# A change to a kernel

A Trainium2 kernel in Tile. Each change is traced through the code before it is run; then its result is given, and at the end why.

## The inputs

From the reference program:

~~~python
kernel_name = 'mk_adj_seq_d2_adj_512_3ed22e'
def setup_inputs(seed: int = 0):
    np.random.seed(seed)
    _w = jnp.asarray
    def _rec_inputs():
        import jax
        import jax.numpy as jnp
        _gk = jax.random.key(seed)
        x = 7.22e-05 + 1 * jax.random.normal(jax.random.fold_in(_gk, 1), (64, 256, 512), jnp.float32)
        _a = jax.random.bernoulli(jax.random.fold_in(_gk, 2), 0.03125, (64, 256, 256))
        _a = jnp.logical_or(_a, jnp.swapaxes(_a, -1, -2))
        _a = jnp.logical_or(_a, jnp.eye(256, dtype=bool))
        _af = _a.astype(jnp.float32)
        adj = _af
        return x, adj
    x, adj = _rec_inputs()
    def _L0_gnn_setup():
        import jax, jax.numpy as jnp
        import numpy as np
        BS, N, H = (8, 2048, 512)
        NEG_INF = -1000000000.0
        LEAKY_SLOPE = 0.01
        key = jax.random.key(seed)
        ks = jax.random.split(key, 8)
        feats = jax.random.normal(ks[0], (BS, N, H), dtype=jnp.float32)
        adj = jax.random.randint(ks[1], (BS, N, N), 0, 2).astype(jnp.float32)
        adj = jnp.maximum(adj, jnp.eye(N, dtype=jnp.float32)[None])
        s = 1.0 / np.sqrt(H)
        return {'feats': feats, 'adj_mat': adj, 'fc_w': jax.random.normal(ks[2], (H, H), dtype=jnp.float32) * s, 'fc_b': jax.random.normal(ks[3], (H,), dtype=jnp.float32) * s, 'q_w': jax.random.normal(ks[4], (1, H), dtype=jnp.float32) * s, 'q_b': jax.random.normal(ks[5], (1,), dtype=jnp.float32) * s, 'k_w': jax.random.normal(ks[6], (1, H), dtype=jnp.float32) * s, 'k_b': jax.random.normal(ks[7], (1,), dtype=jnp.float32) * s}
    _L0_gnn_all = _L0_gnn_setup()
    _L0_gnn_in = {k: v for k, v in _L0_gnn_all.items() if k in ('fc_w', 'fc_b', 'q_w', 'q_b', 'k_w', 'k_b', )}
    del _L0_gnn_all
    def _L1_gnn_setup():
        import jax, jax.numpy as jnp
        import numpy as np
        NUM_HEADS = 8
        EPS = 1e-09
        key = jax.random.key(seed)
        ks = jax.random.split(key, 8)
        B, N, D = (2, 2048, 512)
        s = 1.0 / np.sqrt(D)
        x = jax.random.normal(ks[0], (B, N, D), dtype=jnp.float32)
        adjacency = jax.random.uniform(ks[1], (B, N, N), dtype=jnp.float32)
        W_q = jax.random.normal(ks[2], (D, D), dtype=jnp.float32) * s
        W_k = jax.random.normal(ks[3], (D, D), dtype=jnp.float32) * s
        W_v = jax.random.normal(ks[4], (D, D), dtype=jnp.float32) * s
        b_q = jnp.zeros((D,), jnp.float32)
        b_k = jnp.zeros((D,), jnp.float32)
        b_v = jnp.zeros((D,), jnp.float32)
        w_g = jax.random.normal(ks[5], (2 * D,), dtype=jnp.float32) * (1.0 / np.sqrt(2 * D))
        b_g = jnp.zeros((), jnp.float32)
        return {'x': x, 'adjacency': adjacency, 'W_q': W_q, 'b_q': b_q, 'W_k': W_k, 'b_k': b_k, 'W_v': W_v, 'b_v': b_v, 'w_g': w_g, 'b_g': b_g}
    _L1_gnn_all = _L1_gnn_setup()
    _L1_gnn_in = {k: v for k, v in _L1_gnn_all.items() if k in ('W_q', 'b_q', 'W_k', 'b_k', 'W_v', 'b_v', 'w_g', 'b_g', )}
    del _L1_gnn_all
    return {
        "x": x,
        "adj": adj,
        "L0_gnn_fc_w": _L0_gnn_in["fc_w"],
        "L0_gnn_fc_b": _L0_gnn_in["fc_b"],
        "L0_gnn_q_w": _L0_gnn_in["q_w"],
        "L0_gnn_q_b": _L0_gnn_in["q_b"],
        "L0_gnn_k_w": _L0_gnn_in["k_w"],
        "L0_gnn_k_b": _L0_gnn_in["k_b"],
        "L1_gnn_W_q": _L1_gnn_in["W_q"],
        "L1_gnn_b_q": _L1_gnn_in["b_q"],
        "L1_gnn_W_k": _L1_gnn_in["W_k"],
        "L1_gnn_b_k": _L1_gnn_in["b_k"],
        "L1_gnn_W_v": _L1_gnn_in["W_v"],
        "L1_gnn_b_v": _L1_gnn_in["b_v"],
        "L1_gnn_w_g": _L1_gnn_in["w_g"],
        "L1_gnn_b_g": _L1_gnn_in["b_g"],
    }
~~~

## The kernel

This version passes the check below. Parts that the changes do not touch are left out, as marked.

~~~python
from contextlib import ExitStack
import concourse.bass as bass
import concourse.tile as tile
from concourse import act_sets
from concourse import mybir
from concourse.bass import ts
from concourse.masks import make_identity
from concourse._compat import with_exitstack
F32 = mybir.dt.float32
I32 = mybir.dt.int32
AF = mybir.ActivationFunctionType
ALU = mybir.AluOpType
AX = mybir.AxisListType
ENGINES = {getattr(mybir.EngineType, e) for e in ("PE", "DVE", "Activation", "Pool", "SP")}
P = 128
# ... lines 16 to 38 left out
):
    nc = tc.nc
    NB, N, D = x.shape
    NH = 8
    HD = D // NH
    B = 32
    RS = P // 4
    NC = D // P
    TPG = N // P
    GP = 2
    T = GP * TPG
    TOK = GP * N
    NG = NB // GP
    SCALE = 1.0 / HD**0.5
    HALF = D // 2
# ... lines 54 to 57 left out
    both = [i for i, a in enumerate(act_sets.SETS) if a.name == "natural_log_exp_and_others"]
# ... lines 59 to 69 left out
    def column(src, tag, pool=const, q=nc.sync):
        t = pool.tile([P, NC], F32, tag=tag, name=tag)
        q.dma_start(t, src.rearrange("(c p) -> p c", p=P))
        return t
    def row(src, tag, pool=const):
        n = src.shape[0]
        t = pool.tile([P, n], F32, tag=tag, name=tag)
        nc.sync.dma_start(t, src.unsqueeze(0).to_broadcast([P, n]))
        return t
    def weights(src, tag, pool):
        t = pool.tile([P, NC, D], F32, tag=tag, name=tag)
        nc.sync.dma_start(t, src.rearrange("(c p) d -> p c d", p=P))
        return t
    def transposed_weights(w, pool, take, copy):
        t = pool.tile([P, NC, D], F32, tag="fcT", name="fcT")
        for hc in range(NC):
# ... lines 86 to 88 left out
            copy(t[:, hc, :], pt)
        return t
    wk_row = const.tile([P, D], F32, tag="wk_row", name="wk_row")
    wq_row = const.tile([P, D], F32, tag="wq_row", name="wq_row")
    kqc = const.tile([P, 1], F32, tag="kqc", name="kqc")
    NR, NCHECK = 6, 3
    recip0 = const.tile([P, NG, T], F32, tag="recip0", name="recip0")
    recip1 = const.tile([P, NR, GP, NC, N // B], F32, tag="recip1", name="recip1")
    def fast():
        main = ExitStack()
        with main:
            one = main.enter_context(tc.tile_pool(name="one", bufs=1))
            wts = main.enter_context(tc.tile_pool(name="wts", bufs=1))
            two = main.enter_context(tc.tile_pool(name="two", bufs=2))
# ... lines 103 to 120 left out
            def load_adj(g):
                a_sb = one.tile([P, TPG, GP * N // B, B], F32, tag="adj", name=f"adj_{g}")
                src = af[ts(g, TOK), :].rearrange(
                    "(b r) (j q c) -> q r j b c", r=B, q=P // B, c=B
                )
                for q in range(P // B):
                    nc.sync.dma_start(a_sb[q * B : (q + 1) * B], src[q])
                return a_sb
            def load_x(g):
                x_sb = one.tile([P, T, D], F32, tag="x", name=f"x_{g}")
# ... lines 131 to 141 left out
            fc_nat = one.tile([P, T, D], F32, tag="xT", name="fc_nat")
# ... lines 143 to 149 left out
            rows_0 = rows_of_chunks([q_w[0], k_w[0], fc_b], "rows_0", "oTs")
            x_0 = load_x(0)
# ... lines 152 to 154 left out
            adj_0 = load_adj(0)
# ... lines 156 to 159 left out
            def columns(rows, cols, name):
                n = rows.shape[0]
# ... lines 162 to 167 left out
            wgc_row = row(w_g[D : 2 * D], "wgc_row")
            def rows_of_x():
# ... lines 170 to 175 left out
                rows = one.tile([2, D], F32, tag="junk", name="rows_qk_sb")
                nc.scalar.copy(rows, pr)
                return rows
            def spread_rows(rows):
                for n, dst in enumerate((wq_row, wk_row)):
# ... lines 181 to 185 left out
                    nc.scalar.copy(dst, pt)
            def constant():
                both = two.tile([P, NC], F32, tag="c", name="qk_col")
                part = two.tile([P, 2, T], F32, tag="part", name="qk_fcb")
                nc.vector.tensor_tensor(both, qw_col, kw_col, ALU.add)
                nc.vector.tensor_tensor(both, both, fcb_col, ALU.mult)
                nc.vector.tensor_reduce(part[:, 0, 0:1], both, AX.X, ALU.add)
                pk = bank("pk", False)
                nc.tensor.matmul(
                    pk[:, 0:1], lhsT=part[:, 0, 0:1].to_broadcast([P, P]), rhs=ones[:, 0, 0:1],
                    start=True, stop=True,
                )
                return lambda: nc.vector.scalar_tensor_tensor(
                    kqc, pk[:, 0:1], qb, kb, ALU.add, ALU.add
                )
            def constants_of_projections():
                pc = bank("pc", False)[:, 0:HALF]
                for c in range(NC):
                    for n, (w, o) in enumerate(((wq_sb, 0), (wq_sb, 1), (wv_sb, 0), (wv_sb, 1))):
                        nc.tensor.matmul(
                            pc[ts(n, RS), :], lhsT=fcb_col[:, c : c + 1].to_broadcast([P, RS]),
                            rhs=w[:, c, o * HALF : (o + 1) * HALF],
# ... lines 208 to 210 left out
                rows = two.tile([P, HALF], F32, tag="xt", name="pc_rows")
                nc.scalar.copy(rows, pc)
# ... lines 213 to 222 left out
            def block(w, r, c):
                return w[:, 2 * r : 2 * r + 2, c * HALF : (c + 1) * HALF]
            def blocks_of_weights(w, name):
                a11, a12, a21, a22 = (block(w, f, o) for o, f in ((0, 0), (0, 1), (1, 0), (1, 1)))
                s = wts.tile([P, 3, 2, HALF], F32, tag=f"{name}_s", name=f"{name}_s")
                a_w[name] = {1: a11, 2: a12, 3: s[:, 2], 4: a22, 5: a21, 6: s[:, 0], 7: s[:, 1]}
                return [
                    lambda: nc.vector.tensor_tensor(s[:, 1], a11, a21, ALU.subtract),
                    lambda: nc.vector.tensor_tensor(a21, a21, a22, ALU.add),
# ... lines 232 to 243 stand in the diff
                    return b.rearrange("p (a n m) -> p a n m", a=P // B, m=B)
                def by_chunks(b):
                    return b.rearrange("p (t c n) -> p c t n", t=TPG, c=2)
                def place(b):
                    return b.rearrange("p (n a m) -> p a n m", a=P // B, m=B)
                b11, b12, b21, b22 = (xp[:, f, k] for f, k in ((0, 0), (0, 1), (1, 0), (1, 1)))
                s = one.tile([P, 4, TPG * HALF], F32, tag="tb", name=name)
                given = [by_pieces(b) for b in (b11, b12, b21, b22)]
                t = [place(s[:, n]) for n in range(4)]
                sums = ((given[1], given[0]), (given[3], t[0]), (given[3], given[1]), (given[2], t[1]))
                xc = one.tile([P, 3, TPG * HALF], F32, tag="xT", name=f"{name}_c")
                def issue(n):
                    nc.vector.tensor_tensor(t[n], *sums[n], ALU.subtract)
                def copy(n):
                    nc.scalar.copy(place(xc[:, n]), (given[0], given[2], given[3])[n])
# ... lines 259 to 261 left out
                for n, b in ((1, b11), (2, b21), (3, b22)):
                    blocks[n] = moving(b)
                copies = blocks | {n + 1: by_chunks(xc[:, n]) for n in range(3)}
                return blocks, copies, issue, copy
            class Product:
# ... lines 267 to 269 left out
                def add(self, n, dst, start):
                    a, b = a_w[self.a][n], self.b[n]
                    l, r = (b, a) if self.rows else (a, b)
                    for m in range(2):
                        for k in range(2):
                            o, lk, rk = dst[:, m], l[:, k], r[:, k]
                            if len(rk.shape) == 3:
                                o = o.rearrange("p (t n) -> p t n", t=TPG)
                            elif len(rk.shape) == 4:
                                o = o.rearrange("p (t a m) -> p t a m", t=TPG, m=B)
                            nc.tensor.matmul(
                                o, lhsT=lk[:, ts(m, P)] if len(lk.shape) == 2 else lk[:, m], rhs=rk,
                                start=(start and m == 0 and k == 0), stop=(m == 1 and k == 1),
                                skip_group_check=True,
                            )
                def fresh(self, n):
# ... lines 286 to 292 stand in the diff
                    for m in range(2):
                        nc.scalar.activation(
                            dst[:, m], src[:, m], AF.Identity,
                            bias=self.bias[:, 2 * o + m : 2 * o + m + 1],
                        )
                def keep(self, src, o, n):
                    s = four.tile([P, 2, HALF], F32, tag="s", name=f"{self.name}_s{n}")
# ... lines 300 to 306 stand in the diff
                    if not self.onto:
                        self.s1 = self.keep(self.r, 0, 1)
                        return
                    self.r1 = whole_bank(f"{self.name}_2").rearrange("p (m k) -> p m k", m=2)
                    nc.scalar.copy(self.r1, self.r)
                def p2(self):
# ... lines 313 to 316 left out
                def sum_00(self):
# ... lines 318 to 321 left out
                def p6(self):
                    self.add(6, self.r, False)
                    self.s2 = self.keep(self.r, 1, 2)
                def p7(self):
                    self.r2 = self.fresh(7)
                def p5(self):
                    self.add(5, self.r, False)
                    self.s4 = self.keep(self.r, 1, 4)
                def sum_11(self):
                    self.sum(1, 1, self.r2, self.s4)
                def p3(self):
                    self.add(3, self.r, False)
                    self.read(self.out(0, 1), self.r, 0)
                def p4(self):
                    self.add(4, self.r2, False)
                def sum_10(self):
                    self.sum(1, 0, self.r2, self.s2)
            class Mixed(Product):
                def __init__(self, name, a, b, out, r):
                    super().__init__(name, a, b, out, True)
                    self.recip = r
                def keep(self, src, o, n):
# ... lines 344 to 350 stand in the diff
                    return s
                def sum(self, o, k, src, s):
# ... lines 353 to 359 stand in the diff
                    self.r1 = whole_bank(f"{self.name}_2").rearrange("p (m k) -> p m k", m=2)
                    nc.scalar.copy(self.r1, self.r)
                def p2(self):
                    self.add(2, self.r1, False)
                def sum_00(self):
                    self.sum(0, 0, self.r1, self.out(0, 0))
                def p3(self):
                    self.r3 = self.fresh(3)
                def sum_01(self):
                    self.sum(0, 1, self.r3, self.out(0, 1))
            class Mix:
                def __init__(self, name, a, b, out):
                    self.name, self.a, self.b, self.out = name, a, b, out
                def add(self, n, dst, start):
                    for g in range(GP):
                        for m in range(2):
                            nc.tensor.matmul(
                                dst[:, g, m], lhsT=self.a[n][:, g, ts(m, P)], rhs=self.b[n][:, g],
                                start=(start and g == 0 and m == 0), stop=(g == GP - 1 and m == 1),
                                skip_group_check=True,
                            )
                def fresh(self, n):
                    dst = bank(f"{self.name}_{n}").rearrange("p (g m k) -> p g m k", g=GP, m=2)
                    self.add(n, dst, True)
                    return dst
                def keep(self, src, n):
                    s = four.tile([P, GP, 2, N // 2], F32, tag="s", name=f"{self.name}_s{n}")
                    nc.scalar.copy(s, src)
                    return s
                def sum(self, o, k, src, s):
                    nc.vector.tensor_tensor(self.out(o, k), src, s, ALU.add)
                def p1(self):
                    self.r = self.fresh(1)
                def keep_1(self):
                    self.s1 = self.keep(self.r, 1)
                def p7(self):
                    self.r2 = self.fresh(7)
                def keep_7(self):
                    self.s7 = self.keep(self.r2, 7)
                def p6(self):
                    self.add(6, self.r, False)
                def keep_2(self):
                    self.s2 = self.keep(self.r, 2)
                def p2(self):
                    self.r1 = self.fresh(2)
                def sum_00(self):
                    self.sum(0, 0, self.r1, self.s1)
                def p5(self):
                    self.add(5, self.r, False)
                def sum_11(self):
                    self.sum(1, 1, self.r, self.s7)
                def p4(self):
                    self.add(4, self.r2, False)
                def sum_10(self):
                    self.sum(1, 0, self.r2, self.s2)
                def p3(self):
                    self.add(3, self.r, False)
                def read_3(self):
                    nc.scalar.copy(self.out(0, 1), self.r)
            def dot_rows(src, w_row, init, dst, name):
                junk = one.tile([P, D], F32, tag="junk", name=name)
                nc.vector.tensor_tensor_reduce(
                    out=junk, in0=src, in1=w_row, scale=1.0, scalar=init,
                    op0=ALU.mult, op1=ALU.add, accum_out=dst,
                )
            v_all = one.tile([P, T, D], F32, tag="v", name="v")
# ... lines 426 to 428 left out
            class Group:
# ... lines 430 to 434 left out
                def load_adj(self):
                    self.a = load_adj(self.g)
                def load_x(self):
                    self.x = load_x(self.g)
                def dot_k(self, t):
# ... lines 440 to 443 left out
                def dot_q(self, t):
# ... lines 445 to 447 left out
                def adjt(self, mask=False):
                    g = self.g
                    self.am = two.tile([P, TPG, GP, N], F32, tag="am", name=f"am_{g}")
                    self.e0 = one.tile([P, TPG, GP, N], F32, tag="e0", name=f"e0_{g}")
# ... lines 452 to 454 left out
                    if mask:
                        nc.vector.tensor_scalar(e0, am, 1.0, 1e9, ALU.subtract, ALU.mult)
                def mask(self):
# ... lines 458 to 461 left out
                def add_eps(self):
                    am = self.am.rearrange("p j g i -> p (j g i)")
                    nc.scalar.activation(am, am, AF.Identity, bias=eps)
                def queries(self):
# ... lines 466 to 472 left out
                    nc.scalar.copy(self.qrow, pt)
                def turn_q(self):
                    self.qt = two.tile([P, B], F32, tag="qt", name=f"qt_{self.g}")
                    nc.vector.transpose(self.qt, self.q)
                def spread(self):
# ... lines 478 to 484 left out
                def weights(self, jc):
                    for gr in range(GP):
                        self.logits(jc, gr)
                    self.leaky(jc)
                def logits(self, jc, gr):
# ... lines 490 to 494 left out
                def leaky(self, jc):
# ... lines 496 to 498 left out
                def turn_0(self):
# ... lines 500 to 507 left out
                def part_0(self):
                    nc.vector.tensor_reduce(
                        self.parts_all[:, ALL - TOK // B : ALL],
                        self.es0t.rearrange("p (m c) -> p m c", c=B), AX.X, ALU.add,
                    )
                def recip(self):
# ... lines 514 to 524 left out
                    for q in range(P // B):
                        rows = slice(q * B, (q + 1) * B)
                        nc.scalar.copy(
# ... lines 528 to 530 left out
                def sums(self):
# ... lines 532 to 539 left out
                    self.sms = one.tile([P, P], F32, tag="oTs", name=f"sms_{self.g}")
                    nc.scalar.copy(self.sms, sm)
# ... lines 542 to 547 left out
                def begin_mix(self):
                    g, half = self.g, N // 2
                    self.yT = one.tile([P, NC, TOK], F32, tag="xT", name=f"yT_{g}")
                    self.xs = one.tile([P, 4, GP, HALF], F32, tag="tb", name=f"xs_{g}")
                    self.et = one.tile([P, 3, GP, half], F32, tag="oTs", name=f"et_{g}")
# ... lines 553 to 560 left out
                    es0 = self.es0.rearrange("p (g i n) -> p i g n", g=GP, n=half)
                    xs, et = self.xs, self.et
                    self.sums_x = (
                        (xs[:, 0], self.xb21, self.xb22, ALU.subtract),
                        (xs[:, 1], self.xb11, xs[:, 0], ALU.subtract),
                        (xs[:, 2], self.xb21, self.xb11, ALU.subtract),
                        (xs[:, 3], self.xb12, xs[:, 1], ALU.subtract),
                    )
                    self.sums_e = (
                        (et[:, 0], self.eb12, self.eb11, ALU.subtract),
                        (et[:, 1], self.eb22, et[:, 0], ALU.add),
                        (et[:, 2], self.eb21, et[:, 1], ALU.subtract),
# ... lines 573 to 579 left out
                    yT = self.yT.rearrange("p (f m) (g k n) -> p f k g m n", f=2, g=GP, n=half)
                    self.y = Mix(f"y_{g}", a, b, lambda o, k: yT[:, o, k])
                def sum_x(self, n):
                    dst, l, r, op = self.sums_x[n]
                    nc.gpsimd.tensor_tensor(dst, l, r, op)
                def sum_e(self, n):
                    dst, l, r, op = self.sums_e[n]
                    nc.vector.tensor_tensor(dst, l, r, op)
# ... lines 588 to 598 stand in the diff
                    fp = v_all
                    for t in range(T):
                        pt = bank(f"xTp_{g}_{t}", False)
                        for c in range(NC):
                            nc.tensor.transpose(pt[:, ts(c, P)], self.x[:, t, ts(c, P)], ident)
                        nc.vector.tensor_copy(
                            xT[:, :, ts(t, P)], pt.rearrange("p (c n) -> p c n", c=NC)
# ... lines 606 to 608 left out
                    fcT = transposed_weights(fc_nat, wts, lambda name: bank(name, False), nc.scalar.copy)
                    for t in range(T):
                        self.dot_q(t)
                    def product(t):
                        pp = bank(f"fp_{g}_{t}")
                        for c in range(NC):
                            nc.tensor.matmul(
                                pp, lhsT=xT[:, c, ts(t, P)], rhs=fcT[:, c, :],
                                start=(c == 0), stop=(c == NC - 1),
                            )
                        nc.scalar.copy(fp[:, t, :], pp)
# ... lines 620 to 622 left out
                    for t in range(T):
                        self.dot_k(t)
                    self.adjt(True)
# ... lines 626 to 628 left out
                    self.add_eps()
# ... lines 630 to 634 left out
                    self.sums()
# ... lines 636 to 639 left out
                    self.begin()
                    sums = blocks_of_weights(wv_sb, "v") + blocks_of_weights(fcT, "fc")
                    for t in range(T):
# ... lines 643 to 649 left out
                        for issue in sums[2 * t : 2 * t + 2]:
# ... lines 651 to 655 left out
                        if t > 0:
                            self.x1t(t - 1)
                    self.x1t(T - 1)
# ... lines 659 to 667 stand in the diff
                    self.c = two.tile([P, T], F32, tag="c", name=f"c_{g}")
                    self.qT = one.tile([P, NC, TOK], F32, tag="qT", name=f"qT_{g}")
                    self.kT = one.tile([P, NC, TOK], F32, tag="kT", name=f"kT_{g}")
                    self.v = v_all
                    b, c, self.xsum, self.copy = blocks_of_x1(self.x1T, f"t1b_{g}")
                    self.pv = Product(f"pv_{g}", "v", c, to_v, True, onto=g > 0)
# ... lines 674 to 680 stand in the diff
                    )
                    self.xt = xt
                def put(self, o, k):
                    d = drams.tile([P, TPG * HALF], F32, tag="x1", name=f"xd_{self.g}_{o}{k}")
                    nc.sync.dma_start(d, self.xt)
                    self.d[o, k] = d
                def fetch(self, o, k):
                    src = self.d[o, k].rearrange("(a r) (q n) -> q r a n", r=B, q=P // B)
                    dst = self.x1T[:, o, k].rearrange("(q r) (a n) -> q r a n", r=B, a=P // B)
                    for q in range(P // B):
                        nc.sync.dma_start(dst[q], src[q])
                def x1t(self, t):
                    pt = bank(f"x1Tp_{self.g}_{t}", False)
# ... lines 694 to 704 stand in the diff
                    dot_rows(
                        self.x[:, t, :], wgc_row, 0.0, self.c[:, t : t + 1], f"jc_{self.g}_{t}"
                    )
                def residual(self, gr):
                    tag = ("oTs", "adj")[gr]
                    self.xv = one.tile([P, NC, N], F32, tag=tag, name=f"xv_{self.g}_{gr}")
# ... lines 711 to 719 stand in the diff
                def turn_residual(self, gr):
                    if gr == 0:
                        self.xb = {}
                    pool, tag = (one, "x") if self.g == NG - 1 and gr == 1 else (two, "xb")
                    self.xb[gr] = pool.tile([P, NC * N], F32, tag=tag, name=f"xb_{self.g}_{gr}")
                    nc.vector.transpose(self.xb[gr], self.xv.rearrange("p c i -> p (c i)"))
                def scores(self, u):
                    g, (gr, hg) = self.g, divmod(u, 2)
                    for jc in range(TPG):
# ... lines 729 to 733 left out
                        for pr in range(2):
                            for par in range(2):
                                rows = slice(par * HD, (par + 1) * HD)
                                nc.tensor.matmul(
                                    sc[par][:, pr, :],
                                    lhsT=self.kT[rows, 2 * hg + pr, ts(t, P)],
# ... lines 740 to 745 left out
                def exp(self, u, jc):
# ... lines 747 to 754 left out
                def factor(self, u, jc):
# ... lines 756 to 759 left out
                    )
                def both(self, u):
                    self.esum[u] = one.tile([P, 2, 2, N], F32, tag="es", name=f"es_{self.g}_{u}")
# ... lines 763 to 769 stand in the diff
                        oT = po.rearrange("p (r i) -> p r i", r=2)
                        for pr in range(2):
                            for jc in range(TPG):
                                for par in range(2):
# ... lines 774 to 782 left out
                        nc.scalar.copy(self.oTs[gr][:, hg, :], po)
                def est(self, u):
# ... lines 785 to 788 left out
                    tag = "adj" if u == 3 else "e0"
                    self.turned = one.tile([P, NC * N], F32, tag=tag, name=f"est_{g}_{u}")
                    nc.vector.transpose(self.turned, self.esum[u].rearrange("p a b i -> p (a b i)"))
                def part_of(self, u):
                    nc.vector.tensor_reduce(
                        self.part[:, u % 2, :], self.turned.rearrange("p (m c) -> p m c", c=B),
                        AX.X, ALU.add,
                    )
                def totals_0(self):
# ... lines 798 to 805 left out
                def ratios_0(self):
                    self.rs = recip1[:, (self.g + 1) % NR, 0]
                    nc.vector.reciprocal(self.rs.rearrange("p m b -> p (m b)"), self.tot)
                def totals(self, gr):
# ... lines 810 to 815 left out
                def ratios(self, gr):
                    self.rs = recip1[:, (self.g + 1) % NR, gr]
                    sums = self.all_sums.rearrange("p (a b m) -> p b a m", a=2, b=2)
                    for par in range(2):
                        rows = slice(par * HD, (par + 1) * HD)
                        nc.vector.reciprocal(
                            self.rs[rows].rearrange("p (a n) b -> p a (n b)", a=2), sums[rows, par]
                        )
                def sums_of_e(self, gr):
# ... lines 825 to 836 left out
                    nc.scalar.copy(self.sms1[gr], sm)
                def turn(self, gr):
                    g = self.g
                    self.osb[gr] = one.tile([P, NC * N], F32, tag="osb", name=f"osb_{g}_{gr}")
                    nc.vector.transpose(self.osb[gr], self.oTs[gr].rearrange("p a i -> p (a i)"))
                def ratios_r(self, gr):
# ... lines 843 to 853 left out
                def divide(self, gr):
# ... lines 855 to 862 left out
                def complete(self, gr):
                    nc.vector.tensor_tensor(self.xb[gr], self.osb[gr], self.xb[gr], ALU.add)
                    self.osb[gr] = self.xb[gr]
                def ratios_t(self, gr):
                    self.st = one.tile([P, N], F32, tag="es", name=f"st_{self.g}_{gr}")
                    nc.vector.transpose(self.st, self.sms1[gr])
                def finish(self, gr, hg):
# ... lines 870 to 877 left out
                    nc.vector.transpose(o, self.oTs[gr][:, hg, :])
# ... lines 879 to 882 left out
                    if hg == 1:
                        self.store(gr, gr == 0)
                def store(self, gr, last=False):
                    queues = 2 * (nc.sync, nc.scalar) if last else 4 * (nc.sync,)
                    dst = of[ts(self.g * GP + gr, N), :].rearrange(
                        "(b r) (n q c) -> q r n b c", r=B, q=P // B, c=B
                    )
                    src = self.osb[gr].rearrange("p (n b c) -> p n b c", n=NC, c=B)
                    for q in range(P // B):
                        queues[q].dma_start(dst[q], src[q * B : (q + 1) * B])
            def in_range(lo, hi, name):
                n0, n1 = (hi - lo) * T, (hi - lo) * GP * NC * N // B
                ok = one.tile([P, n0 + n1], F32, tag="junk", name=f"ok_{name}")
                for src, a, b in ((recip0[:, lo:hi].rearrange("p g t -> p (g t)"), 0, n0),
                                  (recip1[:, (lo + 1) % NR : (lo + 1) % NR + hi - lo].rearrange(
                                      "p g a h b -> p (g a h b)"), n0, n0 + n1)):
                    nc.vector.tensor_scalar(ok[:, a:b], src, R_LOW, None, ALU.is_ge)
                    nc.vector.scalar_tensor_tensor(
                        ok[:, a:b], src, R_HIGH, ok[:, a:b], ALU.is_le, ALU.mult
                    )
                okp = const.tile([P, 1], F32, tag=f"okp_{name}", name=f"okp_{name}")
                nc.vector.tensor_reduce(okp, ok, AX.X, ALU.min)
# ... lines 905 to 907 left out
            FIRST = """
                F.features_first
                F.pq.p1 F.pq.keep_1 F.copy:0 F.pk.p1 F.pk.keep_1 F.pv.p1 F.pv.keep_1 F.keys:2 F.keys:3
                F.xsum:0 F.keys:0 F.xsum:1 F.keys:1 X.load_x X.load_adj F.xsum:2 F.pq.p6
                F.pq.p7 F.pq.p2 F.pq.sum_00 F.xsum:3 X.dot_q:0 X.dot_q:1
                F.pq.p5 F.pk.p6 F.pq.sum_11 F.pq.p3 X.dot_q:2 X.dot_q:3 X.turn_q X.spread
                F.pq.p4 F.pq.sum_10 F.copy:1 F.copy:2 X.adjt X.dot_k:0 X.dot_k:1
                F.pk.p7 F.pk.p5 F.pk.sum_11 F.residual:0 X.dot_k:2 F.pk.p2 F.pk.sum_00 X.dot_k:3
                F.turn_residual:0 F.pk.p3 F.pk.p4 F.pk.sum_10 X.mask X.add_eps
                F.pv.p6 F.pv.p7 X.logits:0:0 X.logits:0:1 X.logits:1:0 X.leaky:0 X.logits:1:1
# ... lines 918 to 935 stand in the diff
            def turn_checked():
                checked["row"] = bank("pok", False)[0:1, 0:P]
                nc.tensor.transpose(checked["row"], checked["all"], ident)
            def flag_ready():
                oks = one.tile([1, 2], F32, tag="oks", name="oks")
                nc.vector.tensor_reduce(oks[:, 0:1], checked["row"], AX.X, ALU.min)
                nc.vector.tensor_copy(flag, oks[:, 0:1])
            checked = {}
            def step(d, a, f, n, own):
                f.older = d
                groups = {"D": d, "A": a, "F": f, "X": n}
                pieces = (FIRST if a is None else STEP).split()
                if n is None:
                    pieces = pieces[: pieces.index("F.pk.p4") + 1] + LAST.split()
# ... lines 950 to 961 left out
            with tc.manual_schedule(engines=ENGINES):
# ... lines 963 to 971 left out
                for g in range(NG):
                    n = Group(g + 1) if g + 1 < NG else None
                    def check():
                        if d is not None and d.g % NCHECK == 1:
                            in_range(max(d.g + 1 - NCHECK, 0), d.g + 1, f"{d.g}")
                    own = {
                        "check": check, "check_ranges": check_ranges, "turn_checked": turn_checked,
                        "flag_ready": flag_ready,
# ... lines 980 to 982 left out
    def general(pool):
        w = dict(
            fcb_row=row(fc_b, "fcb_row", pool), bv_row=row(b_v, "bv_row", pool),
            wga_row=row(w_g[0:D], "wga_row", pool), wgc_row=row(w_g[D : 2 * D], "gwgc_row", pool),
# ... lines 987 to 998 left out
        with tc.For_i(0, NG, 1) as g, ExitStack() as stack:
            one = stack.enter_context(tc.tile_pool(name="gone", bufs=1))
# ... lines 1001 to 1005 left out
            def tile_of(shape, name):
                return one.tile([P, *shape], F32, tag=name, name=name)
            tok = bass.ds(g * TOK, TOK)
            x_sb = tile_of([T, D], "gx")
# ... lines 1010 to 1012 left out
            def transposed(src, name):
                dst = tile_of([NC, TOK], name)
                for c in range(NC):
                    pt = bank(f"{name}p{c}")
                    for t in range(T):
                        nc.tensor.transpose(pt[:, ts(t, P)], src[:, t, ts(c, P)], ident)
# ... lines 1019 to 1025 left out
            def dots(src, w_row, init, name):
                dst = tile_of([T], name)
                for t in range(T):
                    junk = tile_of([D], "gjunk")
                    nc.vector.tensor_tensor_reduce(
                        out=junk, in0=src[:, t, :], in1=w_row, scale=1.0, scalar=init,
# ... lines 1032 to 1043 left out
            def softmax(e, sums):
                mx = tile_of([1], "gmx")
                nc.vector.tensor_reduce(mx, e, AX.X, ALU.max, negate=True)
                nc.scalar.activation(e, e, AF.Exp, bias=mx, accum_out=sums)
            xT = transposed(x_sb, "gxT")
# ... lines 1049 to 1051 left out
            fpg = tile_of([T, D], "gfp")
# ... lines 1053 to 1055 left out
            nc.vector.tensor_scalar(neg, a_sb, 1.0, 1e9, ALU.subtract, ALU.mult)
            for t in range(T):
                pf = bank(f"gpf{t}")
                product(pf, lambda c: xT[:, c, ts(t, P)], lambda c: fcT[:, c, :])
                nc.vector.tensor_tensor(fpg[:, t, :], pf, w["fcb_row"], ALU.add)
# ... lines 1061 to 1074 left out
            x1 = tile_of([T, D], "gx1")
            for t in range(T):
# ... lines 1077 to 1082 left out
                nc.vector.scalar_tensor_tensor(
                    x1[:, t, :], po, sm[:, t : t + 1], x_sb[:, t, :], ALU.mult, ALU.add
                )
            x1T = transposed(x1, "gx1T")
            acol = dots(x1, w["wga_row"], w["bg"], "gac")
            ccol = dots(x1, w["wgc_row"], 0.0, "gcc")
# ... lines 1089 to 1097 left out
            kT = tile_of([NC, TOK], "gkT")
            for dst, wt, b, s in (
                (qT, w["wq_sb"], w["bq_col"], SCALE), (kT, w["wk_sb"], w["bk_col"], 1.0)
# ... lines 1101 to 1171 left out
    for i, (shape, dtype) in enumerate(_OUTS):
# ... lines 1173 to 1179 left out
~~~

## The check

Each version is built for the chip and then run in the instruction-level simulator with its race detector on. The run must end, and the outputs must be finite and agree with the reference within bounds. A version can fail by a data race, a semaphore race, a deadlock, NaN or inf, wrong values, a read of memory that it has not written, or a refusal by the build. The simulator fills memory that was never written with NaN and refuses most reads of bytes that still belong to an earlier tile. Tile gives a tile its slot at its first write; tiles of one tag take their slots in the order in which the code first writes them, while other ready work may be reordered; a deadlock over slots is found when the kernel is built.

## Change 1, to the kernel above

~~~diff
--- before.py
+++ after.py
@@ -232,12 +232,19 @@
                     lambda: nc.vector.tensor_tensor(s[:, 0], a21, a11, ALU.subtract),
                     lambda: nc.vector.tensor_tensor(s[:, 2], a12, s[:, 0], ALU.subtract),
                 ]
+            def halves(xT):
+                return xT.rearrange("p (f m) (g k n) -> p f k m g n", f=2, g=GP, n=P)
+            def tiles_of_half(x, k):
+                return x.rearrange("p (g j) d -> p j g d", j=TPG)[:, k]
             def blocks_of_tokens(xT, name):
-                b11, b12, b21, b22 = (block(xT, f, k) for f, k in ((0, 0), (0, 1), (1, 0), (1, 1)))
+                b11, b12, b21, b22 = (
+                    halves(xT)[:, f, k] for f, k in ((0, 0), (0, 1), (1, 0), (1, 1))
+                )
                 s = one.tile([P, 4, 2, N], F32, tag="tb", name=name)
-                sums = ((b12, b11), (b22, s[:, 0]), (b22, b12), (b21, s[:, 1]))
+                t = s.rearrange("p b c (g n) -> p b c g n", g=GP)
+                sums = ((b12, b11), (b22, t[:, 0]), (b22, b12), (b21, t[:, 1]))
                 def issue(n):
-                    nc.vector.tensor_tensor(s[:, n], *sums[n], ALU.subtract)
+                    nc.vector.tensor_tensor(t[:, n], *sums[n], ALU.subtract)
                 return {1: b11, 2: b21, 3: b22, 4: s[:, 3], 5: s[:, 0], 6: s[:, 1], 7: s[:, 2]}, issue
             def blocks_of_x1(xp, name):
                 def by_pieces(b):
@@ -286,7 +293,12 @@
                     dst = bank(f"{self.name}_{n}").rearrange("p (m k) -> p m k", m=2)
                     self.add(n, dst, True)
                     return dst
+                def like(self, src, dst):
+                    if len(dst.shape) == 4:
+                        return src.rearrange("p m (g n) -> p m g n", g=GP)
+                    return src
                 def read(self, dst, src, o):
+                    src = self.like(src, dst)
                     if self.bias is None:
                         nc.scalar.copy(dst, src)
                         return
@@ -300,7 +312,8 @@
                     self.read(s, src, o)
                     return s
                 def sum(self, o, k, src, s):
-                    nc.vector.tensor_tensor(self.out(o, k), src, s, ALU.add)
+                    dst = self.out(o, k)
+                    nc.vector.tensor_tensor(dst, self.like(src, dst), self.like(s, dst), ALU.add)
                 def p1(self):
                     self.r = self.fresh(1)
                 def keep_1(self):
@@ -344,7 +357,7 @@
                     k = n // 4
                     s = four.tile([P, 2, HALF], F32, tag="s", name=f"{self.name}_s{n}")
                     for m in range(2):
-                        nc.scalar.mul(s[:, m], src[:, m], self.recip[:, TPG * k + m : TPG * k + m + 1])
+                        nc.scalar.mul(s[:, m], src[:, m], self.recip[:, TPG * m + k : TPG * m + k + 1])
                     if n == 4:
                         nc.gpsimd.tensor_tensor(self.out(0, k), s, self.out(0, k), ALU.add)
                     nc.gpsimd.tensor_tensor(s, s, self.out(o, k), ALU.add)
@@ -353,7 +366,7 @@
                     dst = self.out(o, k)
                     for m in range(2):
                         nc.vector.scalar_tensor_tensor(
-                            dst[:, m], src[:, m], self.recip[:, TPG * k + m : TPG * k + m + 1],
+                            dst[:, m], src[:, m], self.recip[:, TPG * m + k : TPG * m + k + 1],
                             s[:, m], ALU.mult, ALU.add,
                         )
                 def keep_1(self):
@@ -588,11 +601,13 @@
                 def begin_features(self):
                     g = self.g
                     def of_tokens(src):
-                        return lambda o, k: src[
-                            :, TPG * k : TPG * (k + 1), o * HALF : (o + 1) * HALF
+                        return lambda o, k: tiles_of_half(src, k)[
+                            :, :, o * HALF : (o + 1) * HALF
                         ]
-                    b, self.ysum = blocks_of_tokens(self.yT, f"tb_{g}")
+                    b = {1: halves(self.yT)[:, 0, 0]}
                     self.pf = Mixed(f"pf_{g}", "fc", b, of_tokens(self.x), recip0[:, g, :])
+                def begin_sums(self):
+                    self.pf.b, self.ysum = blocks_of_tokens(self.yT, f"tb_{self.g}")
                 def features_first(self):
                     g = self.g
                     xT = one.tile([P, NC, TOK], F32, tag="qT", name=f"xT_{g}")
@@ -659,9 +674,9 @@
                 def begin(self):
                     g = self.g
                     def to(dst):
-                        return lambda o, k: block(dst, o, k)
+                        return lambda o, k: halves(dst)[:, o, k]
                     def to_v(o, k):
-                        return self.v[:, TPG * k : TPG * (k + 1), o * HALF : (o + 1) * HALF]
+                        return tiles_of_half(self.v, k)[:, :, o * HALF : (o + 1) * HALF]
                     self.d = {}
                     self.sc, self.e, self.esum, self.oTs, self.sms1, self.osb = {}, {}, {}, {}, {}, {}
                     self.x1T = one.tile([P, 2, GP, TPG * HALF], F32, tag="x1T", name=f"x1T_{g}")
@@ -674,7 +689,7 @@
                     self.pq = Product(f"pq_{g}", "q", b, to(self.qT), False, bq_col, onto=g > 0)
                     self.pk = Product(f"pk_{g}", "k", b, to(self.kT), False, onto=g > 0)
                 def turn_x(self, o, k):
-                    x1 = self.x[:, TPG * k : TPG * (k + 1), o * HALF : (o + 1) * HALF]
+                    x1 = tiles_of_half(self.x, k)[:, :, o * HALF : (o + 1) * HALF]
                     xt = two.tile([P, TPG * HALF], F32, tag="xt", name=f"xt_{self.g}_{o}{k}")
                     nc.vector.transpose(
                         xt.rearrange("p (q n m) -> p n q m", q=P // B, m=B), x1
@@ -694,11 +709,11 @@
                     for c in range(NC):
                         nc.tensor.transpose(pt[:, ts(c, P)], self.x[:, t, ts(c, P)], ident)
                     for f in range(2):
-                        x1T = self.x1T[:, f, t // TPG].rearrange(
+                        x1T = self.x1T[:, f, t % TPG].rearrange(
                             "p (a t c m) -> p t c a m", a=P // B, t=TPG, m=B
                         )
                         nc.scalar.copy(
-                            x1T[:, t % TPG],
+                            x1T[:, t // TPG],
                             pt[:, ts(f, HALF)].rearrange("p (c a m) -> p c a m", c=2, m=B),
                         )
                 def keys(self, t):
@@ -711,9 +726,9 @@
                     for c in range(NC):
                         nc.scalar.activation(
                             self.xv[:, c].rearrange("p (t a m) -> p t a m", t=TPG, m=B),
-                            self.x1T[:, c // 2, gr].rearrange(
-                                "p (a t c m) -> p c t a m", a=P // B, t=TPG, m=B
-                            )[:, c % 2],
+                            self.x1T[:, c // 2].rearrange(
+                                "p j (a t c m) -> p c t j a m", a=P // B, t=GP, m=B
+                            )[:, c % 2, gr],
                             AF.Identity,
                             bias=bv_col[:, c : c + 1],
                         )
@@ -763,7 +778,8 @@
                     nc.vector.tensor_tensor(self.esum[u], self.e[u, 0], self.e[u, 1], ALU.add)
                 def attend(self, gr):
                     g = self.g
-                    tag = "adj" if g == NG - 1 and gr == 0 else "oTs"
+                    tag = ("adj", "oTs") if g == NG - 1 else ("oTs", "kT")
+                    tag = tag[gr]
                     self.oTs[gr] = one.tile([P, 2, 512], F32, tag=tag, name=f"oTs_{g}_{gr}")
                     for hg in range(2):
                         po = bank(f"oT_{g}_{gr}_{hg}")
@@ -918,18 +934,43 @@
                 F.pv.p5 F.pv.p2 F.pv.sum_11 X.leaky:1 F.pv.p3 F.pv.p4 F.pv.sum_00 F.pv.sum_10
             """
             STEP = """
-                F.begin_mix F.sum_x:0 F.sum_e:3 F.sum_e:4 F.sum_e:0 F.turn_0 F.sum_x:1 F.sum_e:1 F.part_0 F.sum_x:2 F.sum_e:2 F.sum_x:3 A.scores:0 A.exp:0:0 A.exp:0:1 A.factor:0:0 A.factor:0:1 A.both:0 A.scores:1 A.exp:1:0 A.exp:1:1 A.factor:1:1 A.scores:2 A.exp:2:0 A.exp:2:1 A.scores:3 A.exp:3:0 A.exp:3:1 F.y.p1 F.y.keep_1 F.y.p7 F.y.keep_7 F.y.p6 F.y.keep_2 F.y.p2 F.y.sum_00 F.y.p5 F.y.sum_11 F.y.p4 F.y.sum_10 F.recip D.ratios:1 D.divide:1 F.y.p3 F.y.read_3 F.begin_features F.ysum:0 F.ysum:1 F.pf.p1 F.pf.keep_1 F.ysum:2 F.pf.p3 F.ysum:3 F.pf.p2 F.pf.sum_00 F.pf.p6 F.pf.p7 F.pf.p5 F.pf.sum_11 F.pf.sum_01 F.begin F.turn_x:0:0 F.put:0:0 F.turn_x:1:1 F.fetch:0:0 F.put:1:1 F.turn_x:0:1 A.factor:1:0 A.factor:2:0 A.factor:2:1 A.factor:3:1 A.factor:3:0 A.est:0 A.both:1 A.part_of:0 A.residual:1 A.attend:0 A.est:1 D.complete:1 A.part_of:1 A.turn:0 F.put:0:1 A.attend:1 F.copy:0 F.fetch:0:1 A.totals_0 A.ratios_0 F.pf.p4 F.fetch:1:1 F.pf.sum_10 F.pq.p1 F.turn_x:1:0 F.put:1:0 F.fetch:1:0 A.both:2 F.xsum:0 F.pq.keep_1 F.keys:2 F.pk.p1 F.pk.keep_1 F.xsum:1 F.xsum:2 F.keys:3 A.est:2 D.store:1 F.keys:0 A.divide:0 F.pv.p1 F.keys:1 F.pv.keep_1 F.pq.p6 F.pq.p7 F.pq.p2 A.complete:0 X.load_x F.pq.sum_00 A.part_of:2 F.pq.p5 F.pq.sum_11 F.pk.p6 F.copy:2 F.xsum:3 A.turn_residual:1 F.pq.p3 F.pq.p4 A.both:3 X.load_adj X.dot_q:0 X.dot_q:1 F.pq.sum_10 X.dot_q:2 F.copy:1 X.dot_q:3 X.turn_q A.turn:1 X.dot_k:0 F.pk.p7 F.pk.p5 F.pk.sum_11 X.dot_k:1 X.adjt F.pk.p2 X.mask F.pk.p3 F.pk.p4 X.spread X.dot_k:2 X.dot_k:3 check F.pv.p6 A.est:3 F.pk.sum_00 F.pv.p7 X.logits:1:1 F.pv.p5 F.residual:0 F.pv.p2 F.pk.sum_10 A.part_of:3 X.add_eps X.logits:0:0 X.logits:0:1 F.pv.sum_11 F.pv.p3 X.leaky:0 X.logits:1:0 X.leaky:1 F.pv.sum_00 A.store:0 F.turn_residual:0 F.pv.p4 F.pv.sum_10
+                F.begin_mix F.sum_x:0 F.sum_e:3 F.sum_e:4 F.sum_e:0 F.turn_0 F.sum_x:1
+                F.sum_e:1 F.part_0 F.sum_x:2 F.sum_e:2 F.sum_x:3 A.scores:0 A.exp:0:0
+                A.exp:0:1 A.factor:0:0 A.factor:0:1 A.both:0 A.scores:1 A.exp:1:0 A.exp:1:1
+                A.factor:1:1 A.scores:2 A.exp:2:0 A.exp:2:1 A.scores:3 A.exp:3:0 A.exp:3:1
+                F.y.p1 F.y.keep_1 F.y.p2 F.y.sum_00 F.y.p6 F.y.keep_2 F.y.p7 F.y.keep_7
+                F.y.p5 F.y.sum_11 F.recip D.ratios:1 F.begin_features F.pf.p1 F.pf.keep_1
+                F.y.p3 F.y.read_3 F.y.p4 F.y.sum_10 F.begin_sums F.ysum:0 F.ysum:1 F.pf.p3
+                F.ysum:2 F.ysum:3 F.pf.p6 F.pf.p2 F.pf.sum_00 F.pf.p5 F.pf.sum_01 F.pf.p7
+                F.pf.sum_11 D.divide:1 F.begin F.turn_x:0:0 F.put:0:0 F.turn_x:1:1
+                F.fetch:0:0 F.put:1:1 F.turn_x:0:1 A.factor:1:0 A.factor:2:0 A.factor:2:1
+                A.factor:3:1 A.factor:3:0 A.est:0 A.both:1 A.part_of:0 A.residual:1
+                A.attend:0 A.est:1 D.complete:1 A.part_of:1 A.turn:0 F.put:0:1 A.attend:1
+                F.copy:0 F.fetch:0:1 A.totals_0 A.ratios_0 F.pf.p4 F.fetch:1:1 F.pf.sum_10
+                F.pq.p1 F.turn_x:1:0 F.put:1:0 F.fetch:1:0 A.both:2 F.xsum:0 F.pq.keep_1
+                F.keys:2 F.pk.p1 F.pk.keep_1 F.xsum:1 F.xsum:2 F.keys:3 A.est:2 D.store:1
+                F.keys:0 A.divide:0 F.pv.p1 F.keys:1 F.pv.keep_1 F.pq.p6 F.pq.p7 F.pq.p2
+                A.complete:0 X.load_x F.pq.sum_00 A.part_of:2 F.pq.p5 F.pq.sum_11 F.pk.p6
+                F.copy:2 F.xsum:3 A.turn_residual:1 F.pq.p3 F.pq.p4 A.both:3 X.load_adj
+                X.dot_q:0 X.dot_q:1 F.pq.sum_10 X.dot_q:2 F.copy:1 X.dot_q:3 X.turn_q
+                A.turn:1 X.dot_k:0 F.pk.p7 F.pk.p5 F.pk.sum_11 X.dot_k:1 X.adjt F.pk.p2
+                X.mask F.pk.p3 F.pk.p4 X.spread X.dot_k:2 X.dot_k:3 check F.pv.p6 A.est:3
+                F.pk.sum_00 F.pv.p7 X.logits:1:1 F.pv.p5 F.residual:0 F.pv.p2 F.pk.sum_10
+                A.part_of:3 X.add_eps X.logits:0:0 X.logits:0:1 F.pv.sum_11 F.pv.p3
+                X.leaky:0 X.logits:1:0 X.leaky:1 F.pv.sum_00 A.store:0 F.turn_residual:0
+                F.pv.p4 F.pv.sum_10
             """
             LAST = """
                 F.pk.sum_00 F.pk.sum_10 F.residual:0 A.store:0 F.turn_residual:0 A.est:3
-                A.part_of:3 F.pv.p6 F.scores:2 F.exp:2:0 F.exp:2:1 F.scores:3 F.exp:3:0 F.exp:3:1 F.scores:0 F.exp:0:0 F.exp:0:1 F.scores:1 F.exp:1:0 F.exp:1:1 F.pv.p7
-                A.totals:1 F.pv.p5 F.pv.p3 F.residual:1 F.factor:2:0 F.factor:2:1
-                F.factor:3:0 F.factor:3:1 F.factor:0:0 F.factor:0:1 F.factor:1:0 F.pv.sum_11
-                A.ratios:1 F.factor:1:1 A.divide:1 A.complete:1 A.store:1 F.turn_residual:1
-                F.sums_of_e:1 F.sums_of_e:0 F.attend:1 F.ratios_t:1 F.ratios_r:1
-                F.ratios_t:0 F.ratios_r:0 F.pv.p2 check_ranges F.pv.sum_00 F.pv.p4
-                turn_checked F.finish:1:0 F.pv.sum_10 F.finish:1:1 F.attend:0 flag_ready
-                F.finish:0:0 F.finish:0:1
+                A.part_of:3 F.pv.p6 F.scores:2 F.exp:2:0 F.exp:2:1 F.scores:3 F.exp:3:0
+                F.exp:3:1 F.scores:0 F.exp:0:0 F.exp:0:1 F.scores:1 F.exp:1:0 F.exp:1:1
+                F.pv.p7 A.totals:1 F.pv.p5 F.pv.p3 F.residual:1 F.factor:2:0 F.factor:2:1
+                F.factor:3:0 F.factor:3:1 F.factor:0:0 F.pv.sum_11 F.pv.p2 F.factor:0:1
+                F.pv.p4 F.factor:1:0 F.pv.sum_00 A.ratios:1 F.factor:1:1 F.pv.sum_10
+                F.sums_of_e:1 F.sums_of_e:0 A.divide:1 A.complete:1 A.store:1
+                F.turn_residual:1 F.attend:1 F.ratios_t:1 F.ratios_r:1 F.ratios_t:0
+                F.ratios_r:0 check_ranges turn_checked F.finish:1:0 F.finish:1:1 F.attend:0
+                flag_ready F.finish:0:0 F.finish:0:1
             """
             def check_ranges():
                 in_range(NG - NCHECK, NG, "last")
~~~

### Trace

1. Hunks in order.
- `halves` and `tiles_of_half` are added. `blocks_of_tokens` views yT through `halves` and the `tb` tile through its own rearrange.
- `like` is added, and `read` and `sum` use it for 4-D destinations (qT, kT).
- The `Mixed` recip index changes from `TPG * k + m` to `TPG * m + k`.
- `begin_features` gives only block 1, and `begin_sums` is new (tag `tb`).
- `begin`, `to_v`, `turn_x`, `x1t` and `residual` change which tokens form half k.
- `attend` puts gr 1 of every group but the last in tag `kT`.
- STEP and LAST are reordered.

2. Meaning of k. N=256, so TPG=2, GP=2, T=4, TOK=512 and tile t = g*2+j. Formerly k was the graph; now k is j. `halves` splits 512 columns as g2, k2, n128, so f=0,k=0 has shape [128, 2, 2, 128], covering columns 0-127 and 256-383. The mix writes `yT` through `"p (f m) (g k n) -> p f k g m n"`, with the same k. One quarter of the mix is therefore exactly one operand of the features product.

3. Does `Product.add` take the right slice? In `pf`, l is the token block. `l[:, k]` is [128, 2, 128], three dims, so `lk[:, m]` is graph m. For the summed blocks `s[:, n]`, `lk` is [128, 256] and `ts(m, P)` picks columns 0-127 for graph 0. The write goes through `t`, which splits (g n) in that order. Output m is thus graph m and half k, and the tile is 2m+k. The new index gives 0 and 2 for k=0, 1 and 3 for k=1. `tiles_of_half(src, k)` selects the same tiles, so the scales match.

4. x1T. `x1t` writes block `t % TPG`, inner slot `t // TPG`: t=0 gives (0,0), t=1 (1,0), t=2 (0,1), t=3 (1,1). `turn_x` sends graphs 0 and 1 of half k in the same inner order, still as [128, 2, 256]. The unchanged put and fetch move whole blocks. `residual` forms [p, c, t, j, a, m] and indexes `[:, c % 2, gr]`, leaving [128, 2, 4, 32] with j outside a, as the destination `(t a m)` needs. These are consistent.

5. Is the 4-D destination legal? For qT, dst is [128, 2, 2, 128] and `like` splits 256 columns into 2 by 128. Product columns come as `"p (t n)"` with t the graph, so values land in place. With bias, `dst[:, m]` and `src[:, m]` are both [128, 2, 128]. `keep` passes a 3-D s, which `like` leaves alone; v is 3-D too. PSUM is read only by ScalarE and VectorE, which the Trainium skill's page on PSUM permits; the GpSimd ops stay on SBUF tiles.

6. New mix order: p1, keep_1, p2, sum_00, p6, keep_2, p7, keep_7, p5, sum_11, then p3, read_3, p4, sum_10. r holds M1, M1+M6 (kept), then +M5. sum_11 reads it with M7 before p3 adds, and p4 enters r2 only after keep_7. All values hold.

7. Does `pf.p1` read unwritten yT? It uses `halves(self.yT)[:, 0, 0]`, the block sum_00 wrote. Does features work overwrite x before y.p3 and y.p4 read it? Counting from the diff, Mixed `keep_1` holds only the whole-bank tile and its copy. The first writes to x are in pf.sum_00 and p5, after y.sum_10. This closes.

8. Does `tb` deadlock? `begin_sums` allocates it and ysum:0 is its first write, after every y product that can read xs. pf.p1 needs only `b[1]`, and pf.b is complete before p3. Inside pf, p5 precedes sum_01, which adds onto out(0,1) already increased by `keep` with n=4; p7 precedes sum_11, which precedes p4. Correct.

9. PSUM: at pf.keep_1, y.r, y.r2, pf.r and pf.r1 are live, four banks. Later in STEP, with `onto`, pq, pk and pv each hold r and r1 before pq.p7, and that one makes seven. The allocator lines are left out, but the added overlap is smaller than one the schedule already holds.

10. Tag `kT`: the order of first writes is A.kT, A's oTs_1 at A.attend:1, then F.kT. A.scores:0 to 3 are all issued before A.attend:1, so A.kT can release. F.kT is first written at F.pk.sum_11; F.pk.keep_1 and p6 write other tiles. A.turn:1, the printed reader of oTs_1, is issued before F.pk.p7. In the last step, cutting at F.pk.p4 still includes A.turn:1. The 4 KiB tile fits the 8 KiB slot. No cycle appears.

11. Tag `oTs`: et must survive until y.p3 and y.p4, and F.recip now precedes both. The old order also placed recip before y.p3, but whether p3 reads et stands in omitted lines, as does most of recip; no conflict is printed. The next oTs write visible is A.attend:0, after all y products.

12. Does attend now need more of v? Yes: each graph spans both halves. In LAST, pv.sum_11, p3's read, sum_00 and sum_10 all come before F.attend:1 and F.attend:0. The pv order is p6, p7, p5, p3, sum_11, p2, p4, sum_00, sum_10, so sum_11 reads r2 before p4 adds. F.scores:2 follows pk.sum_00 and pk.sum_10, so kT is whole. In STEP, v is complete from the previous step. This closes.

13. D.divide:1 moves behind F.pf.sum_11 but remains between D.ratios:1 and D.complete:1. In LAST, A.ratios:1 precedes A.divide:1, then complete and store. F.turn_residual:1 precedes F.attend:0, which reuses tag `adj`.

14. No fault follows from the printed lines. The riskiest new access is A.attend:1 into slot `kT`, closed by A.turn:1 standing before F.pk.sum_11; next is pf.p1 on a partial yT, closed by y.sum_00. The residual risk is in omitted allocator and recip lines. The forecast is a pass.

Verdict before the run: it passes the check (chance of passing: 84 in 100).

### Result

The version passed the check.

## Why change 1 passed

A near version read memory that it had not written, or went out of bounds:

~~~text
RuntimeError: Attempt to read data for sbuf tensor yT_1_605 (id: 92) accessed memory that's potentially conflicting with
  - t1b_0_c_357 (line 261, id: 59)
~~~

From that version to this one:

~~~diff
--- before.py
+++ after.py
@@ -605,5 +605,5 @@
                             :, :, o * HALF : (o + 1) * HALF
                         ]
-                    b = {1: block(self.yT, 0, 0)}
+                    b = {1: halves(self.yT)[:, 0, 0]}
                     self.pf = Mixed(f"pf_{g}", "fc", b, of_tokens(self.x), recip0[:, g, :])
                 def begin_sums(self):
~~~

The riskiest place is `F.pf.p1`, which STEP now issues right after `F.begin_features`, before `F.y.p3 F.y.read_3 F.y.p4 F.y.sum_10`. At that point only `F.y.sum_00` and `F.y.sum_11` have written `yT`. The mix writes through `"p (f m) (g k n) -> p f k g m n"`, so `sum_00` fills the chunks of f=0 at columns 0-127 and 256-383. `b = {1: halves(self.yT)[:, 0, 0]}` names exactly those bytes.

In the near version `block(self.yT, 0, 0)` takes `c * HALF : (c + 1) * HALF`, columns 0-255. Columns 128-255 of f=0 belong to out(0, 1), which `read_3` writes later. The `yT` tile has tag `xT`, shared with the `xc` copies that `blocks_of_x1` names `f"{name}_c"`. So those bytes still belonged to the previous group's copies, and the message says so: a read of `yT_1_605` meets `t1b_0_c_357`. The rule, a refusal of bytes that still belong to an earlier tile, comes from the stated check and the message. The other operands, 2 to 7, arrive with `begin_sums`, after `sum_10`.

On a chip. No chip run of this version is shown, and a pass in the simulator leaves that open.

The trace in hindsight. The forecast was right. Steps 2 and 7 decided it: the mix's quarter equals the operand of `pf.p1`, and `sum_00` wrote it. Step 9's counts hold: four banks at pf.keep_1, and seven at pq.p7, where with `onto` pq, pk and pv each hold r and r1 and pq's r2 is the seventh. Step 10's release of `kT` before `F.pk.sum_11` and step 11's `oTs` order rested partly on left-out lines, as did step 9's allocator; the pass settles these for the simulator and build.

To carry over. When a consumer is moved ahead of some writers of its tile, compare the exact columns its view names with those the already issued writers fill, especially where the tile reuses a tag.
